# A change to a kernel

A Trainium2 kernel in raw Bass. Each change is traced through the code before it is run; then its result is given, and at the end why.

## The inputs

From the reference program:

~~~python
kernel_name = 'mk_seq_preln_d2_jaxref_r8_e3ba84'
~~~

The reference program's inputs, by name, type and shape:

~~~text
L0_attn_x: float32 [16, 512, 128]
L0_attn_Wq: float32 [128, 128]
L0_attn_bq: float32 [128]
L0_attn_Wk: float32 [128, 128]
L0_attn_bk: float32 [128]
L0_attn_Wv: float32 [128, 128]
L0_attn_bv: float32 [128]
L0_attn_Wo: float32 [128, 128]
L0_attn_bo: float32 [128]
L0_attn_m: float32 [16]
L0_ffn_gate_w: float32 [8, 128]
L0_ffn_gate_bias: float32 [8]
L0_ffn_w1: float32 [8, 128, 128]
L0_ffn_w3: float32 [8, 128, 128]
L0_ffn_w2: float32 [8, 128, 128]
L0_ffn_sw1: float32 [256, 128]
L0_ffn_sw3: float32 [256, 128]
L0_ffn_sw2: float32 [128, 256]
L1_attn_Wq: float32 [128, 128]
L1_attn_Wk: float32 [128, 128]
L1_attn_Wv: float32 [128, 128]
L1_attn_Wo: float32 [128, 128]
L1_ffn_norm_weight: float32 [128]
L1_ffn_router_weight: float32 [16, 128]
L1_ffn_router_bias: float32 [16]
L1_ffn_fc1_weight: float32 [16, 512, 128]
L1_ffn_fc1_bias: float32 [16, 512]
L1_ffn_fc2_weight: float32 [16, 128, 512]
L1_ffn_fc2_bias: float32 [16, 128]
~~~

## The kernel

This version passes the check below. Parts that the changes do not touch are left out, as marked.

~~~python
import numpy as np
import concourse.bass as bass
import concourse.mybir as mybir
from contextlib import ExitStack
F32, BF16, F16, I32, I16, U16 = (mybir.dt.float32, mybir.dt.bfloat16, mybir.dt.float16, mybir.dt.int32, mybir.dt.int16,
                                 mybir.dt.uint16)
ALU = mybir.AluOpType
ACT = mybir.ActivationFunctionType
X = mybir.AxisListType.X
P = 128
BATCH, SEQ, D = 16, 512, 128
Q = SEQ // P
TOK = BATCH * SEQ
TILES = TOK // P
HEADS, HD = 16, 8
# ... lines 16 to 23 left out
SCALE = float(1.0 / np.sqrt(HD))
MASKED = -1.0e38
PARTS = 3
QK_ROWS = PARTS * PARTS * HD
MX_ROW = QK_ROWS
K_ROWS = QK_ROWS + PARTS
FILLS = HEADS // 2 * 5
# ... lines 31 to 33 left out
def build_kernel(nc, a, out):
    ctx = ExitStack()
    with ctx:
# ... lines 37 to 53 left out
        blockdiag = sb("blockdiag", [P, HEADS, HD])
# ... lines 55 to 77 left out
        m_b = sb1("m_b", [P, HEADS])
        inv_scaling = sb1("inv_scaling", [P, HEADS])
        kv_scale = sb1("kv_scale", [P, HEADS, HD])
# ... lines 81 to 88 left out
        w_qk = sb1("w_qk", [P, 2, HD, HEADS])
# ... lines 90 to 98 left out
        n2 = sb1("n2", [P, Q, 2 * HEADS])
        rn = sb1("rn", [P, Q, 2 * HEADS])
        rt = sb1("rt", [P, Q, 2 * HEADS])
# ... lines 102 to 129 left out
        vp = sb1("vp", [P, Q, HEADS, 32])
        QT = sb1("QT", [P, HEADS, SEQ], BF16)
        KT = sb1("KT", [P, HEADS, SEQ], BF16)
        nm = sb1("nm", [P, Q, HEADS])
        nmr = sb1("nmr", [P, Q, HEADS])
        nmp = sb1("nmp", [P, 2, Q, PARTS, HEADS // 2], BF16)
        nmT = sb1("nmT", [PARTS * HEADS // 2, 2, SEQ], BF16)
# ... lines 137 to 210 left out
        names = """s_wfront s_wexperts s_wback s_cst s_one s_scal s_x s_lnf s_xres s_varf s_rsf s_T1 s_nT1 s_kvq s_kvqe s_sq
            s_kqn s_kvt s_kvm s_qT s_qnT s_kvo s_kvoc s_at0 s_x1 s_x1n s_T2 s_nT2 s_lgm s_lge s_exf s_lgx s_gates
            s_h1 s_h3 s_sil s_hh s_ym s_gd s_x1g s_x2 s_fc
            s_pad s_wqk s_lnb s_varb s_rsb s_T3 s_nT3 s_q s_k s_v s_p1 s_r1 s_p2 s_p3 s_vp s_qkw s_qk0 s_qk1 s_S s_red s_nmp s_nmt
# ... lines 215 to 218 left out
        S = {n: sem(n) for n in names}
        block = ctx.enter_context(nc.Block())
        FW, EW, BW = 16 * 11, 16 * 3, 16 * 7
# ... lines 222 to 246 left out
        def _(sp):
            sp.dma_start(xin[:], a["L0_attn_x"][0].rearrange("(q p) d -> p q d", p=P)).then_inc(S["s_x"], 16)
            for dst, src in (
# ... lines 250 to 252 left out
                (w_o0[:], a["L0_attn_Wo"]), (b_o0[:], bcast_rows(a["L0_attn_bo"], D)), (m_b[:], bcast_rows(a["L0_attn_m"], HEADS)),
                (gate_w[:], a["L0_ffn_gate_w"]), (gate_b[:], bcast_rows(a["L0_ffn_gate_bias"], E0)),
            ):
                sp.dma_start(dst, src).then_inc(S["s_wfront"], 16)
# ... lines 257 to 271 left out
            def back_dmas(b, half):
                if isinstance(b, int) and b == 0:
                    sp.wait_ge(S["s_pad"], 3)
# ... lines 275 to 277 left out
                heads = slice(half * HEADS // 2, (half + 1) * HEADS // 2)
                for shift in range(PARTS):
                    r = slice(shift * PARTS * HD, (shift + 1) * PARTS * HD)
                    for t, w, part in ((QT, 0, 0), (KT, 1, shift)):
                        rows = qk_parts[b, w, part:part + PARTS].rearrange("c (d h) t -> (c d) h t", h=HEADS)
                        sp.dma_start(t[r, heads], rows[:, heads]).then_inc(S[f"s_qk{half}"], 16)
            def max_dmas(b, half):
                sp.wait_ge(S["s_nmT"], 2 * b + half + 1)
                apart(sp)
                n = HEADS // 2
# ... lines 288 to 294 left out
            def residual_dmas(b):
                sp.wait_ge(S["s_x3"], b + 1)
                apart(sp)
                x3b = x3[:, b * Q:(b + 1) * Q] if isinstance(b, int) else x3[:, bass.ts(b, Q)]
# ... lines 299 to 301 left out
                sp.wait_ge(S["s_xres"], b)
                apart(sp)
                sp.dma_start(xin[:], a["L0_attn_x"][b].rearrange("(q p) d -> p q d", p=P)).then_inc(S["s_x"], 16)
            def both(step, b):
                step(b, 0)
                step(b, 1)
            load_x(1)
            part_dmas(0)
            both(back_dmas, 0)
            load_x(2)
            both(max_dmas, 0)
            part_dmas(1)
            both(back_dmas, 1)
            with sp.Fori(1, BATCH - 2) as i:
                load_x(i + 2)
                residual_dmas(i - 1)
                both(max_dmas, i)
                part_dmas(i + 1)
                back_dmas(i + 1, 0)
                row_dmas(i - 1)
                back_dmas(i + 1, 1)
            n = BATCH - 1
            residual_dmas(n - 2)
            both(max_dmas, n - 1)
            part_dmas(n)
            back_dmas(n, 0)
            row_dmas(n - 2)
            back_dmas(n, 1)
            residual_dmas(n - 1)
            both(max_dmas, n)
            row_dmas(n - 1)
            residual_dmas(n)
            row_dmas(n)
            sp.wait_ge(S["s_rowd"], 16 * BATCH)
            sp.wait_ge(S["s_gn"], 2)
            sp.dma_start(xn_rows.rearrange("(t p) c -> p t c", p=P)[:, :, D:], gates1[:]).then_inc(S["s_gnd"], 16)
            sp.wait_ge(S["s_idx"], 1)
            sp.dma_start(fb1[:], a["L1_ffn_fc1_bias"]).then_inc(S["s_fb"], 16)
            def weights(e, k):
                sp.dma_start(fc1[k][:], a["L1_ffn_fc1_weight"][:, e]).then_inc(S[f"s_fw{k}"], 16)
                sp.dma_start(fc2[k][:], a["L1_ffn_fc2_weight"][:, e]).then_inc(S[f"s_fw{k}"], 16)
                sp.dma_start(fb2[k][:], a["L1_ffn_fc2_bias"][e].partition_broadcast(P)).then_inc(S[f"s_fw{k}"], 16)
            weights(0, 0)
            weights(1, 1)
            with sp.Fori(1, E1 // 2) as i:
                for k in range(2):
                    sp.wait_ge(S["s_ys"], 2 * i + k - 1)
                    apart(sp)
                    weights(2 * i + k, k)
            sp.wait_ge(S["s_sc"], 16 * CC * E1)
            sp.wait_ge(S["s_x3d"], 16 * BATCH)
        @block.gpsimd
        def _(pool):
            c = [0]
            def const(ins):
                c[0] += 1
                ins.then_inc(S["s_cst"], 1)
                pool.wait_ge(S["s_cst"], c[0])
            for t in (ident, identb):
                const(pool.memset(t[:], 0.0))
                const(pool.affine_select(t[:], t[:], [[-1, P]], ALU.not_equal, 1.0, base=0, channel_multiplier=1))
            const(pool.memset(mask_q[:], 0.0))
            last_ = mask_q[:, SEQ - P:]
            const(pool.affine_select(last_, last_, [[-1, P]], ALU.is_ge, MASKED, base=0, channel_multiplier=1))
            const(pool.memset(mask_k[:], 0.0))
            const(pool.affine_select(mask_k[:], mask_k[:], [[1, P]], ALU.is_ge, MASKED, base=0, channel_multiplier=-1))
            const(pool.memset(blockdiag[:], 1.0))
            const(pool.affine_select(blockdiag[:], blockdiag[:], [[-HD, HEADS], [0, HD]], ALU.is_ge, 0.0, base=0, channel_multiplier=1))
            const(pool.affine_select(blockdiag[:], blockdiag[:], [[HD, HEADS], [0, HD]], ALU.is_ge, 0.0, base=HD - 1, channel_multiplier=-1))
            const(pool.memset(below[:], 1.0))
            const(pool.affine_select(below[:], below[:], [[1, E0], [-1, E0]], ALU.is_ge, 0.0, base=-1, channel_multiplier=0))
# ... lines 373 to 378 stand in the diff
            def add_gated(f, e):
                pool.wait_ge(S["s_gd"], ADDED * f + e + 1)
                pool.wait_ge(S["s_x1g"], ADDED * f + e)
                pool.tensor_tensor(x1[:], x1[:], gd[:, e % 2], ALU.add).then_inc(S["s_x1g"], 1)
            def max_parts(b, half):
                heads = slice(half * HEADS // 2, (half + 1) * HEADS // 2)
                done = 6 * b + 3 * half
                pool.wait_ge(S["s_red"], FILLS * b + (half + 1) * FILLS // 2)
                apart(pool)
                pool.tensor_copy(nmp[:, half, :, 0], nm[:, :, heads]).then_inc(S["s_mstep"], 1)
                pool.wait_ge(S["s_mstep"], done + 1)
                apart(pool)
                pool.tensor_tensor(nmr[:, :, heads], nm[:, :, heads], nmp[:, half, :, 0], ALU.subtract).then_inc(S["s_mstep"], 1)
                pool.wait_ge(S["s_mstep"], done + 2)
                apart(pool)
                pool.tensor_copy(nmp[:, half, :, 1], nmr[:, :, heads]).then_inc(S["s_mstep"], 1)
                pool.wait_ge(S["s_mstep"], done + 3)
                apart(pool)
                pool.tensor_tensor(nmp[:, half, :, 2], nmr[:, :, heads], nmp[:, half, :, 1], ALU.subtract).then_inc(S["s_nmp"], 1)
            def choice_constants():
                for m in range(1 - GJ, GJ):
                    if m == 1 - GJ:
                        const(pool.memset(same_e[:], 0.0))
                        const(pool.memset(earlier_e[:], 0.0))
                    const(pool.affine_select(same_e[:], same_e[:], [[-1, P]], ALU.not_equal, 1.0, base=E1 * m, channel_multiplier=1))
                    if m > 0:
                        const(pool.affine_select(earlier_e[:], earlier_e[:], [[-1, P]], ALU.not_equal, 1.0, base=E1 * m, channel_multiplier=1))
                const(pool.memset(quad[:], 1.0))
                const(pool.affine_select(quad[:], quad[:], [[-4, P // 4], [0, 4]], ALU.is_ge, 0.0, base=0, channel_multiplier=1))
                const(pool.affine_select(quad[:], quad[:], [[4, P // 4], [0, 4]], ALU.is_ge, 0.0, base=3, channel_multiplier=-1))
                pool.memset(found_high[:], -2.0 ** 15).then_inc(S["s_ec"], 1)
                pool.memset(found_low[:], 0.0).then_inc(S["s_ec"], 1)
                pool.memset(target[:], CAP - 0.5).then_inc(S["s_ec"], 1)
                pool.memset(sides[:, 0:2], 1.0).then_inc(S["s_ec"], 1)
                pool.memset(sides[:, 2:3], -1.0).then_inc(S["s_ec"], 1)
                for i in range(8):
                    pool.memset(weight[:, i:i + 1], 4.0 ** (7 - i)).then_inc(S["s_ec"], 1)
                pool.wait_ge(S["s_ec"], 13)
                pool.tensor_tensor(digit_by[:], weight[:, :, None].to_broadcast([P, 8, 3]), sides[:, None, :].to_broadcast([P, 8, 3]), ALU.mult)\
                    .then_inc(S["s_ec"], 1)
                pool.wait_ge(S["s_ec"], 14)
                pool.tensor_copy(ahead[:, :, 0], weight[:]).then_inc(S["s_ec"], 1)
                pool.tensor_tensor(ahead[:, :, 1], weight[:], weight[:], ALU.add).then_inc(S["s_ec"], 1)
                pool.wait_ge(S["s_ec"], 16)
                pool.tensor_scalar(ahead[:, :, 2], weight[:], -3.0, 0.5, ALU.mult, ALU.add).then_inc(S["s_ec"], 1)
                pool.iota(lows[:], [[-TILES, 16]], base=0, channel_multiplier=0, allow_small_or_imprecise_dtypes=True).then_inc(S["s_ec"], 1)
                pool.iota(known[:], [[0, 4], [P * TILES + P, 16]], base=-15 * (P * TILES + P), channel_multiplier=0,
                          allow_small_or_imprecise_dtypes=True).then_inc(S["s_ec"], 1)
            def x_phase(f, b, t, g):
                for e in range(U0):
                    if b is not None and e == 6:
                        max_parts(b, 0)
                    if g is not None and e == 3:
                        power(f_rs[:, 0:Q], f_ve[:, 0:Q], "s_varf", "s_rsf", 2 * g + 1)
                    if g is not None and e == 5:
                        pool.wait_ge(S["s_x"], 16 * g + 16)
                        pool.wait_ge(S["s_wfront"], FW)
                        pool.wait_ge(S["s_x1"], g)
                        pool.tensor_tensor(xres[:], xin[:], b_o0[:, None, :].to_broadcast([P, Q, D]), ALU.add).then_inc(S["s_xres"], 1)
                    if f is not None and e >= 2:
                        add_gated(f, e - 2)
                if f is not None:
                    add_gated(f, E0)
# ... lines 442 to 447 stand in the diff
                    for w in range(2):
                        pool.wait_ge(S["s_r1"], 2 * r + w + 1)
                        apart(pool)
                        pool.tensor_copy(qkp[:, w, 1], qkr[:, w]).then_inc(S["s_p2"], 1)
                        pool.wait_ge(S["s_p2"], 2 * r + w + 1)
                        pool.tensor_tensor(qkp[:, w, 2], qkr[:, w], qkp[:, w, 1], ALU.subtract).then_inc(S["s_p3"], 1)
                if t is not None:
                    power(t_rs[:], t_ve[:], "s_vart", "s_rst", 2 * t + 1)
                    power(t_rs2[:], t_ve[:], "s_vart", "s_rst", 2 * t + 2)
                if f is not None:
                    power(f_rs[:, 0:Q], f_ve[:, 0:Q], "s_varf", "s_rsf", 2 * f + 2)
                if isinstance(f, int) and f == 0:
                    choice_constants()
            looped(pool, x_phase, y_phase)
            pool.wait_ge(S["s_l1c"], BATCH)
            pool.wait_ge(S["s_rowd"], 16 * BATCH)
            pool.memset(ones[:], 1.0).then_inc(S["s_ec"], 1)
            pool.tensor_copy(tile_of[:], tcol[:, :, :, None].to_broadcast([P, 8, GJ, E1])).then_inc(S["s_ec"], 1)
            def gather(k, c):
                pool.indirect_dma_start(got[k % 2][:, c], None, xn_rows, bass.IndirectOffsetOnAxis(cur[k][:, c:c + 1], 0)).then_inc(S[f"s_got{k % 2}"], 16)
            pool.wait_ge(S["s_cnt3"], 16)
            pool.wait_ge(S["s_slT"], 1)
            pool.memset(found[:, :, :, 16:17], 0.0).then_inc(S["s_ec"], 1)
            pool.wait_ge(S["s_gnd"], 16)
            pool.wait_ge(S["s_x3d"], 16 * BATCH)
            for k in range(2):
                pool.wait_ge(S["s_cur"], k + 1)
                for c in range(CC):
                    gather(k, c)
            def pool_expert(e, k, more_rows=True):
                if more_rows:
                    pool.wait_ge(S["s_cur"], e + 3)
                    pool.wait_ge(S["s_xet"], e + 1)
                    pool.wait_ge(S["s_gatec"], e + 1)
                    apart(pool)
                    for c in range(CC):
                        gather((k + 2) % 4, c)
                pool.wait_ge(S["s_con"], e + 1)
                pool.wait_ge(S["s_sc"], 16 * CC * e)
                apart(pool)
                for c in range(CC):
                    pool.indirect_dma_start(out_rows, bass.IndirectOffsetOnAxis(cur[k][:, c:c + 1], 0), contrib[k % 2][:, c], None,
                                            compute_op=ALU.add).then_inc(S["s_sc"], 16)
            with pool.Fori(0, E1 // 4 - 1) as i:
                for k in range(4):
                    pool_expert(4 * i + k, k)
            for k in range(4):
                pool_expert(E1 - 4 + k, k, k < 2)
        def scores(pe, b, n, by_key):
            pair, f = divmod(n, 5)
            h = 2 * pair + (f // 2 if f < 4 else 0)
            bank = ba[n % 3]
            if f in (0, 2):
                groups = [(h, 3 if not by_key else 0, 0)]
            elif f in (1, 3):
                groups = [(h, 2, 0), (h, 0, 384)] if not by_key else [(h, 1, 0), (h, 3, 384)]
            else:
                groups = [(h, 1, 0), (h + 1, 1, 256)] if not by_key else [(h, 2, 0), (h + 1, 2, 256)]
            diagonal = []
            for head, blk, col in groups:
                first_ = not diagonal
                if by_key:
                    w = SEQ - blk * P
                    pe.matmul(bank[:, col:col + w], lhsT=KT[0:K_ROWS, head, blk * P:(blk + 1) * P],
                              rhs=QT[0:K_ROWS, head, blk * P:], start=first_, stop=False)
                    diagonal.append(col // P)
                else:
                    w = (blk + 1) * P
                    last = pe.matmul(bank[:, col:col + w], lhsT=QT[0:QK_ROWS, head, blk * P:(blk + 1) * P],
                                     rhs=KT[0:QK_ROWS, head, 0:w], start=first_, stop=len(groups) == 1)
                    diagonal.append((col + w) // P - 1)
# ... lines 519 to 521 left out
            if by_key or n_ > 1:
                last = pe.matmul(blocks, lhsT=identb[:], rhs=mask[:, None, :].to_broadcast([P, n_, P]), start=False, stop=True)
# ... lines 524 to 536 left out
        def _(pe):
# ... lines 538 to 605 left out
            def r_turn(r):
                if isinstance(r, int) and r == 0:
# ... lines 608 to 650 left out
            def turn_maxima(b, half):
# ... lines 652 to 657 left out
                for q in range(Q):
                    last = pe.transpose(bo[:].bitcast(BF16)[0:PARTS * HEADS // 2, q * P:(q + 1) * P],
                                        nmp[:, half, q].rearrange("p c h -> p (c h)"), identb[:])
                last.then_inc(S["s_nmt"], 1)
            def x_phase(f, b, t, g):
# ... lines 663 to 673 left out
                if isinstance(f, int) and f == 0:
# ... lines 675 to 708 left out
            def y_phase(b, f, r, t):
# ... lines 710 to 721 left out
                def outputs(k, *beside):
# ... lines 723 to 729 left out
                    for blk in range(Q):
                        for j in range(4):
                            last = pe.matmul(bo[32 * j:32 * j + 32, blk * P:], lhsT=vp[:, blk, 4 * k + j],
# ... lines 733 to 739 left out
                def if_f(step, *args):
                    if f is not None:
                        step(f, *args)
# ... lines 743 to 749 left out
                if_f(f_kvq, 0)
                fills(1, 2)
                if_f(f_kvq, 1)
# ... lines 753 to 763 left out
                if_f(f_kv)
                fills(20, 21)
                outputs(1, 22, 23, 24)
                if_f(f_kvo)
# ... lines 768 to 770 left out
                if_f(f_out)
# ... lines 772 to 777 left out
                if_f(f_turn_x1)
# ... lines 779 to 781 left out
                if_f(f_gate)
# ... lines 783 to 787 left out
            pe.wait_ge(S["s_wfront"], FW)
            pe.wait_ge(S["s_one"], 1)
# ... lines 790 to 852 left out
        def _(act):
# ... lines 854 to 856 left out
            act.wait_ge(S["s_wfront"], FW)
            act.activation(inv_scaling[:], m_b[:], ACT.Exp, scale=-1.0).then_inc(S["s_scal"], 1)
            act.wait_ge(S["s_scal"], 3)
            act.activation(inv_scaling[:], inv_scaling[:], ACT.Exp, scale=-float(np.log(SEQ))).then_inc(S["s_scal"], 1)
            def x_phase(f, b, t, g):
                if f is not None:
                    act.activation(warm[:], m_b[:, 0:1], ACT.Silu)
                for e in range(U0):
# ... lines 865 to 879 left out
                    if b is not None and e == 8:
                        copy(nmT[:, 0], bo[:].bitcast(BF16)[0:PARTS * HEADS // 2, 0:SEQ], "s_nmt", 2 * b + 1, "s_nmT")
# ... lines 882 to 886 left out
            def y_phase(b, f, r, t):
# ... lines 888 to 899 left out
                if b is not None:
                    copy(nmT[:, 1], bo[:].bitcast(BF16)[0:PARTS * HEADS // 2, 0:SEQ], "s_nmt", 2 * b + 2, "s_nmT")
# ... lines 902 to 932 left out
                if r is not None:
                    act.wait_ge(S["s_pv"], 4 * r)
                    copy(vp[:, :, :, 0:HD], facc[:].rearrange("p (q h d) -> p q h d", q=Q, h=HEADS), "s_v", r + 1, "s_vp")
            looped(act, x_phase, y_phase)
            act.wait_ge(S["s_rowd"], 16 * BATCH)
            act.wait_ge(S["s_g1x"], 1)
            act.activation(gates1[:], gates1[:], ACT.Exp).then_inc(S["s_g1e"], 1)
            high16 = keys[:].bitcast(I16).rearrange("p (w t) -> p w t", t=2)[:, :, 1]
            for first, data in ((0, high16), (8, low[:])):
                for i in range(first, first + 8):
                    act.wait_ge(S["s_cand"], i + 1)
                    act.activation(signs[:], data, ACT.Sign, bias=cand[:, 2:3], accum_out=cnts[:, 2:3]).then_inc(S["s_cnt3"], 1)
            act.wait_ge(S["s_ec"], 19)
            act.wait_ge(S["s_ramp"], 1)
            for half in range(2):
                n = slice(half * W // 8, (half + 1) * W // 8)
                tiles = ramp[:, 1, half * W // 2:(half + 1) * W // 2].rearrange("p (n e) -> p n e", e=4)
                for l in range(16):
                    last = act.activation(stairs[:, n, 1, l], tiles, ACT.Relu, bias=lows[:, l:l + 1])
                last.then_inc(S["s_hot_t"], 1)
            act.wait_ge(S["s_fb"], 16)
            def turned(e, k):
                act.activation(fb1c[k][:], fb1[:, e], ACT.Copy).then_inc(S["s_bc1"], 1)
                act.wait_ge(S["s_xet"], e + 1)
                act.activation(xe[k][:], fa[0][:], ACT.Copy, scale=norm_col[:]).then_inc(S["s_xe"], 1)
            def act_expert(e, k, more=True):
                act.wait_ge(S["s_bc1"], e + 1)
                for f in range(FC):
                    act.wait_ge(S["s_up"], FC * e + f + 1)
                    act.activation(hT[k][:, f], [fa[1], fa[2], ba[0], ba[1]][f][:], ACT.Gelu, bias=fb1c[k][:, f:f + 1]).then_inc(S["s_hT"], 1)
                if more:
                    turned(e + 1, 1 - k)
            turned(0, 0)
            with act.Fori(0, E1 // 2 - 1) as i:
                act_expert(2 * i, 0)
                act_expert(2 * i + 1, 1)
            act_expert(E1 - 2, 0)
            act_expert(E1 - 1, 1, False)
        @block.vector
        def _(dve):
            class Steps:
                def __init__(self, name, per_batch):
                    self.sem, self.per, self.n, self.b, self.paired = S[name], per_batch, 0, 0, False
                def start(self, b):
                    assert self.n in (0, self.per), self.n
                    self.b, self.n = b, 0
                def __call__(self, ins, wait=True):
                    self.n += 1
                    ins.then_inc(self.sem, 1)
                    if wait:
                        dve.wait_ge(self.sem, self.b * self.per + self.n)
                        apart(dve)
                def last(self):
                    dve.wait_ge(self.sem, self.b * self.per + self.n)
                    apart(dve)
                def halves(self, op):
                    for half in range(2):
                        if self.paired or half:
                            dve.wait_ge(self.sem, self.b * self.per + self.n - 1)
                            apart(dve)
                        self.n += 1
                        op(slice(half * Q // 2, (half + 1) * Q // 2)).then_inc(self.sem, 1)
                    self.paired = True
                def join(self):
                    self.paired = False
                    dve.wait_ge(self.sem, self.b * self.per + self.n)
                    apart(dve)
            fc, rc, tc = Steps("s_fc", 59), Steps("s_rstep", 8), Steps("s_tc", 11)
            def stats(step, x, st, mv):
                for q in range(Q):
                    step(dve.bn_stats(st[:, q], x[:, q]), q == Q - 1)
                for q in range(Q):
                    step(dve.bn_aggr(mv[:, q], st[:, q]), q == Q - 1)
            def center(dst, x, mv, rs, done):
# ... lines 1007 to 1025 stand in the diff
                stats(fc, xin, f_st, f_mv)
                dve.tensor_scalar(f_ve[:, 0:Q], f_mv[:, :, 1], EPS, None, ALU.add).then_inc(S["s_varf"], 1)
            def f_center(f):
                dve.wait_ge(S["s_rsf"], 2 * f + 1)
                center(lambda q: f_n[:, q], xin, f_mv, f_rs, "s_lnf")
            def f_bias(f, half):
                for q in range(2 * half, 2 * half + 2):
                    dve.wait_ge(S["s_kvq"], Q * f + q + 1)
                    dve.tensor_tensor(kvq[:, q], fa[(q + 1) % 3][:, 0:3 * D], b_kvq[:], ALU.add).then_inc(S["s_kvqe"], 1)
            def f_l2(f):
                dve.wait_ge(S["s_sq"], f + 1)
                fc.halves(lambda q: dve.tensor_reduce(n2[:, q], sq[:, q].rearrange("p q (g d) -> p (q g) d", d=HD), X, ALU.add))
                fc.halves(lambda q: dve.tensor_scalar(n2[:, q], n2[:, q], L2_EPS_SQ, None, ALU.max))
                fc.halves(lambda q: dve.tensor_scalar(rn[:, q].bitcast(I32), n2[:, q].bitcast(I32), -0.5, float(0x5F3759DF), ALU.mult, ALU.add))
                f_newton(1)
            def f_newton(steps):
                for _ in range(steps):
                    fc.halves(lambda q: dve.scalar_tensor_tensor(rt[:, q], n2[:, q], -0.5, rn[:, q], ALU.mult, ALU.mult))
                    fc.halves(lambda q: dve.tensor_tensor(rt[:, q], rt[:, q], rn[:, q], ALU.mult))
                    fc.halves(lambda q: dve.scalar_tensor_tensor(rn[:, q], rt[:, q], 1.5, rn[:, q], ALU.add, ALU.mult))
            def f_scale(f):
                f_newton(2)
                fc.join()
                for w in range(2):
                    heads = kvq[:, :, 2 * w * D:(2 * w + 1) * D].rearrange("p q (h d) -> p q h d", d=HD)
                    last = dve.tensor_tensor(heads, heads, rn[:, :, w * HEADS:(w + 1) * HEADS, None].to_broadcast([P, Q, HEADS, HD]), ALU.mult)
                last.then_inc(S["s_kqn"], 1)
            def f_kvm(f):
                dve.wait_ge(S["s_kvt"], f + 1)
                dve.tensor_tensor(kvm[:], fa[2][:, 0:P], kv_scale[:].rearrange("p h d -> p (h d)"), ALU.mult).then_inc(S["s_kvm"], 1)
            def f_x1(f):
                dve.wait_ge(S["s_at0"], f + 1)
                dve.wait_ge(S["s_xres"], f + 1)
                dve.tensor_tensor(x1[:], fa[2][:].rearrange("p (q d) -> p q d", q=Q), xres[:], ALU.add).then_inc(S["s_x1"], 1)
                dve.wait_ge(S["s_x1"], f + 1)
                apart(dve)
                stats(fc, x1, f_st, f_mv)
                dve.tensor_scalar(f_ve[:, 0:Q], f_mv[:, :, 1], EPS, None, ALU.add).then_inc(S["s_varf"], 1)
                dve.wait_ge(S["s_rsf"], 2 * f + 2)
                center(lambda q: f_n[:, q], x1, f_mv, f_rs, "s_x1n")
            def f_logits(f):
                dve.wait_ge(S["s_lgm"], f + 1)
                dve.tensor_copy(lg[:], fa[1][:, 0:Q * E0].rearrange("p (q e) -> p q e", q=Q)).then_inc(S["s_lge"], 1)
                dve.wait_ge(S["s_lge"], f + 1)
                fc(dve.tensor_reduce(lm[:], lg[:], X, ALU.max))
                dve.tensor_tensor(lg[:], lg[:], lm[:, :, None].to_broadcast([P, Q, E0]), ALU.subtract).then_inc(S["s_lgx"], 1)
            def f_gates(f):
                dve.wait_ge(S["s_exf"], f + 1)
                bc = lambda t, q: t[:, q, :, None].to_broadcast([P, Q // 2, E0, E0])
                fc.halves(lambda q: dve.tensor_reduce(ls[:, q], sc[:, q], X, ALU.add))
                fc.halves(lambda q: dve.reciprocal(ls[:, q], ls[:, q]))
                fc.halves(lambda q: dve.tensor_tensor(sc[:, q], sc[:, q], ls[:, q, None].to_broadcast([P, Q // 2, E0]), ALU.mult))
                fc.halves(lambda q: dve.tensor_tensor(bs[:, q], sc[:, q], gate_b[:, None, :].to_broadcast([P, Q // 2, E0]), ALU.add))
                others = lambda q: bs[:, q, None, :].to_broadcast([P, Q // 2, E0, E0])
                fc.halves(lambda q: dve.tensor_tensor(eq[:, q], others(q), bc(bs, q), ALU.is_equal))
                fc.halves(lambda q: dve.tensor_tensor(gt[:, q], others(q), bc(bs, q), ALU.is_gt))
            def f_rank(f):
                fc.halves(lambda q: dve.tensor_tensor(eq[:, q], eq[:, q], below[:, None].to_broadcast([P, Q // 2, E0, E0]), ALU.mult))
                fc.halves(lambda q: dve.tensor_tensor(gt[:, q], gt[:, q], eq[:, q], ALU.add))
                fc.halves(lambda q: dve.tensor_reduce(rank[:, q], gt[:, q], X, ALU.add))
                fc.join()
                dve.scalar_tensor_tensor(gates[:], rank[:], TOPK - 0.5, sc[:], ALU.is_lt, ALU.mult).then_inc(S["s_gates"], 1)
            def product(f, e):
                dve.wait_ge(S["s_sil"], U0 * f + e + 1)
                dve.wait_ge(S["s_h3"], U0 * f + e + 1)
                dve.wait_ge(S["s_ym"], U0 * f + max(e - 1, 0))
                dve.tensor_tensor(hh[:, e % 2], sil[:, e % 2], fa[1][:], ALU.mult).then_inc(S["s_hh"], 1)
            def maxima(b, n):
                pair, f = divmod(n, 5)
                h, bank = 2 * pair + (f // 2 if f < 4 else 0), ba[n % 3]
                dve.wait_ge(S["s_S"], FILLS * b + n + 1)
# ... lines 1097 to 1105 left out
            def norm(b, k):
                dve.wait_ge(S["s_tr"], 4 * b + k + 1)
                o4 = bo[:].rearrange("p (q j r) -> p q j r", q=Q, j=4)
                dve.reciprocal(rden[:], o4[:, :, :, HD]).then_inc(S["s_rden"], 1)
                dve.wait_ge(S["s_rden"], 4 * b + k + 1)
                dve.tensor_tensor(ao[:, :, 4 * k * HD:4 * (k + 1) * HD].rearrange("p q (j d) -> p q j d", d=HD),
                                  o4[:, :, :, 0:HD], rden[:, :, :, None].to_broadcast([P, Q, 4, HD]), ALU.mult).then_inc(S["s_norm"], 1)
            def x3_of(b):
                return x3[:, b * Q:(b + 1) * Q] if isinstance(b, int) else x3[:, bass.ts(b, Q)]
# ... lines 1115 to 1120 left out
                dve.wait_ge(S["s_x3"], t + 1)
                apart(dve)
                stats(tc, x3_of(t), t_st, t_mv)
                dve.tensor_scalar(t_ve[:], t_mv[:, :, 1], EPS, None, ALU.add).then_inc(S["s_vart"], 1)
            def t_square(t):
                dve.wait_ge(S["s_rst"], 2 * t + 1)
                tc(dve.tensor_tensor(t_ve[:], t_mv[:, :, 1], t_rs[:], ALU.mult))
                tc(dve.tensor_tensor(t_ve[:], t_ve[:], t_rs[:], ALU.mult))
                dve.tensor_scalar(t_ve[:], t_ve[:], EPS, None, ALU.add).then_inc(S["s_vart"], 1)
            def t_row(t):
                dve.wait_ge(S["s_rst"], 2 * t + 2)
                tc(dve.tensor_tensor(t_sc[:], t_rs[:], t_rs2[:], ALU.mult))
                dve.wait_ge(S["s_rowd"], 16 * t)
                center(lambda q: row[:, q, 0:D], x3_of(t), t_mv, t_sc, "s_row")
            def t_logits(t):
                dve.wait_ge(S["s_l1"], t + 1)
                lb = logits_flat[:, t * Q:(t + 1) * Q] if isinstance(t, int) else logits_flat[:, bass.ts(t, Q)]
                dve.tensor_tensor(lb, facc[:, 0:Q * E1].rearrange("p (q e) -> p q e", q=Q),
                                  router_b[:, None, :].to_broadcast([P, Q, E1]), ALU.add).then_inc(S["s_l1c"], 1)
            def x_phase(f, b, t, g):
                if b is not None:
                    for n in range(first):
                        maxima(b, n)
                if t is not None:
                    norm(t, 3)
                for e in range(U0):
                    if f is not None:
                        product(f, e)
                    if t is not None and e == 3:
                        t_x3(t)
                    if g is not None and e == 2:
                        f_norm(g)
                    if g is not None and e == 8:
                        f_center(g)
                    if b is not None:
                        for n in fills_of[e]:
                            maxima(b, n)
                if f is not None:
                    dve.wait_ge(S["s_ym"], U0 * f + U0)
                    dve.wait_ge(S["s_x1g"], ADDED * f + ADDED)
                    dve.tensor_tensor(x3_of(f), facc[:].rearrange("p (q d) -> p q d", q=Q), x1[:], ALU.add).then_inc(S["s_x2"], 1)
            def r_norm(r):
                rc.start(r)
                if isinstance(r, int) and r == 0:
                    dve.wait_ge(S["s_wback"], BW)
                    for w, t in enumerate((w_q1, w_k1)):
                        dve.tensor_copy(w_qk[:, w], t[:].rearrange("p (h d) -> p d h", d=HD)).then_inc(S["s_wqk"], 1)
                dve.wait_ge(S["s_x2"], r + 1)
                apart(dve)
                stats(rc, x3_of(r), b_st, b_mv)
                dve.tensor_scalar(b_ve[:], b_mv[:, :, 1], EPS, None, ALU.add).then_inc(S["s_varb"], 1)
            def r_center(r):
                dve.wait_ge(S["s_rsb"], r + 1)
                center(lambda q: b_n[:, q], x3_of(r), b_mv, b_rs, "s_lnb")
            def r_rest(r, w):
                dve.wait_ge(S["s_p1"], 2 * r + w + 1)
                dve.tensor_tensor(qkr[:, w], facc[:], qkp[:, w, 0], ALU.subtract).then_inc(S["s_r1"], 1)
            def outputs(b, k):
                dve.wait_ge(S["s_pv"], 4 * b + k + 1)
                dve.tensor_copy(oT[:], bo[:]).then_inc(S["s_oT"], 1)
            def y_phase(b, f, r, t, rest=False):
                def if_b(step, k):
                    if b is not None:
                        step(b, k)
                def if_f(step, *w):
                    if f is not None:
                        step(f, *w)
                def if_r(step, *w):
                    if r is not None:
                        step(r, *w)
                def if_t(step):
# ... lines 1192 to 1201 stand in the diff
                if_r(r_rest, 0)
                if_f(f_scale)
                if_b(outputs, 0)
                if_r(r_rest, 1)
                if_t(t_stats)
                if_b(norm, 0)
                if_f(f_kvm)
                if_t(t_square)
                if_t(t_row)
                if_b(outputs, 1)
                if_b(norm, 1)
                if_f(f_x1)
                if_b(outputs, 2)
                if_t(t_logits)
                if_b(norm, 2)
                if_f(f_logits)
                if_f(f_gates)
                if_f(f_rank)
                if_b(outputs, 3)
            def y_whole(b, f, r, t):
# ... lines 1222 to 1227 stand in the diff
            x_phase(1, 0, None, 2)
            y_whole(0, 2, 1, None)
            x_phase(2, 1, 0, 3)
            y_phase(1, 3, 2, 0)
            with dve.Fori(2, BATCH - 2) as i:
                y_phase(i - 1, i + 1, i, i - 2, True)
                x_phase(i + 1, i, i - 1, i + 2)
                y_phase(i, i + 2, i + 1, i - 1)
            n = BATCH - 1
            y_phase(n - 2, n, n - 1, n - 3, True)
            x_phase(n, n - 1, n - 2, None)
            y_whole(n - 1, None, n, n - 2)
            x_phase(None, n, n - 1, None)
            y_whole(n, None, None, n - 1)
            x_phase(None, None, n, None)
            y_whole(None, None, None, n)
            dve.wait_ge(S["s_l1c"], BATCH)
            dve.wait_ge(S["s_rowd"], 16 * BATCH)
            dve.tensor_copy(logits_gj[:].rearrange("p g (j e) -> p g j e", j=GJ),
                            logits_flat[:].rearrange("p (j g) e -> p g j e", g=8)).then_inc(S["s_gj"], 1)
            gs = Steps("s_fs", 5)
            gs.start(0)
            gs(dve.tensor_reduce(gmax[:], logits_flat[:], X, ALU.max))
            dve.tensor_tensor(gates1[:], logits_flat[:], gmax[:, :, None].to_broadcast([P, TILES, E1]), ALU.subtract).then_inc(S["s_g1x"], 1)
            ks = Steps("s_keys", 5)
            ks.start(0)
            ks(dve.tensor_reduce(own4[:], ident[:].rearrange("p (h e) -> p e h", e=4), X, ALU.add))
            dve.wait_ge(S["s_LTt"], 1)
            ks(dve.tensor_scalar(LT[:, 0:512], fa[0][:], 0.0, None, ALU.add), False)
            ks(dve.tensor_scalar(LT[:, 512:], fa[1][:], 0.0, None, ALU.add))
            dve.wait_ge(S["s_ec"], 19)
            LOW31 = 2 ** 31 - 1
            ks(dve.tensor_scalar(half_i[:], LT[:].bitcast(I32), 31, LOW31, ALU.arith_shift_right, ALU.bitwise_and))
            ks(dve.tensor_tensor(keys[:], LT[:].bitcast(I32), half_i[:], ALU.bitwise_xor))
            high16 = keys[:].bitcast(I16).rearrange("p (w t) -> p w t", t=2)[:, :, 1]
            unsigned_low = keys[:].bitcast(U16).rearrange("p (w t) -> p w t", t=2)[:, :, 0]
            sr = Steps("s_sr", 44)
            sr.start(0)
            def next_base(key, i):
                sr(dve.scalar_tensor_tensor(base3[:], sides[:], key[:], ahead[:, i], ALU.mult, ALU.add))
            def digits(first, data, key):
                for i in range(8):
                    if i == 0:
                        dve.tensor_copy(cand[:], base3[:]).then_inc(S["s_cand"], 1)
                    else:
                        dve.scalar_tensor_tensor(cand[:], digit_by[:, i - 1], digit[:], base3[:], ALU.mult, ALU.add).then_inc(S["s_cand"], 1)
                    dve.wait_ge(S["s_cand"], first + i + 1)
                    for k in range(2):
                        last = dve.tensor_scalar(passed[:, k], data, cand[:, k:k + 1], None, ALU.is_ge, ALU.add, accum_out=cnts[:, k:k + 1])
                    last.then_inc(S["s_cnt"], 1)
                    if i > 0:
                        sr(dve.scalar_tensor_tensor(key[:], digit[:], 4.0 ** (8 - i), key[:], ALU.mult, ALU.add))
                    if i < 7:
                        next_base(key, i + 1)
                    dve.wait_ge(S["s_tot"], first + i + 1)
                    sr(dve.scalar_tensor_tensor(okm[:], fa[2][:, 0:3], 0.0, targets[:], ALU.add, ALU.is_ge, accum_out=digit[:]))
                sr(dve.scalar_tensor_tensor(key[:], digit[:], 1.0, key[:], ALU.mult, ALU.add))
            def set_targets():
                dve.tensor_scalar(targets[:, 0:2], sides[:, 0:2], target[:], None, ALU.mult).then_inc(S["s_set"], 1)
                dve.tensor_scalar(targets[:, 2:3], target[:], 2.0, -float(TOK), ALU.mult, ALU.add).then_inc(S["s_set"], 1)
            set_targets()
            next_base(found_high, 0)
            digits(0, high16, found_high)
            ls_ = Steps("s_low", 2)
            ls_.start(0)
            dve.tensor_scalar(passed[:, 0], high16, found_high[:], None, ALU.is_gt, ALU.add, accum_out=cnt[:]).then_inc(S["s_gth"], 1)
            next_base(found_low, 0)
            dve.wait_ge(S["s_gth"], 1)
            apart(dve)
            ls_(dve.scalar_tensor_tensor(low[:], high16, found_high[:], unsigned_low, ALU.is_equal, ALU.mult))
            dve.wait_ge(S["s_gthc"], 1)
            ls_(dve.scalar_tensor_tensor(target[:], fa[2][:, 0:1], -1.0, target[:], ALU.mult, ALU.add))
# ... lines 1300 to 1316 left out
            ec(dve.tensor_tensor_scan(above_at[:], ones[:], above_t[:], offs[:, 0:1], ALU.mult, ALU.add))
            dve.tensor_tensor(above_at[:], above_at[:], above_t[:], ALU.mult).then_inc(S["s_rc"], 1)
            ec(dve.tensor_tensor_scan(equal_at[:], ones[:], equal_t[:], offs[:, 3:4], ALU.mult, ALU.add))
            dve.tensor_tensor(equal_at[:], equal_at[:], equal_t[:], ALU.mult).then_inc(S["s_rc"], 1)
# ... lines 1321 to 1326 left out
            dve.scalar_tensor_tensor(ramp[:, 1], low4[:], float(TILES), tile_of[:].rearrange("p g j e -> p (g j e)"), ALU.mult, ALU.add)\
               .then_inc(S["s_ramp"], 1)
            sl(dve.tensor_scalar(hi[:], slot16[:], -16, None, ALU.bitwise_and), False)
            sl(dve.tensor_scalar(ramp[:, 0], low4[:], float(P), pcol[:], ALU.mult, ALU.add))
# ... lines 1331 to 1341 left out
            gs(dve.tensor_tensor(own, own, picked[:], ALU.mult))
            gs(dve.tensor_reduce(gsum[:], gates1[:], X, ALU.add))
            gs(dve.scalar_tensor_tensor(gsum[:], gsum[:], 0.0, gsum[:], ALU.is_le, ALU.add))
            dve.reciprocal(gsum[:], gsum[:]).then_inc(S["s_gn"], 1)
            dve.wait_ge(S["s_gn"], 1)
            dve.tensor_tensor(gates1[:], gates1[:], gsum[:, :, None].to_broadcast([P, TILES, E1]), ALU.mult).then_inc(S["s_gn"], 1)
            dve.wait_ge(S["s_list"], 1)
            for q, bank in enumerate([ba[0], ba[1], ba[2], bo]):
                dve.tensor_tensor(diag[:, q], bank[:, 0:P].rearrange("p (w l e) -> p w l e", w=2, e=4),
                                  own4[:, None, None, :].to_broadcast([P, 2, 16, 4]), ALU.mult).then_inc(S["s_diag"], 1)
# ... lines 1352 to 1357 left out
            dve.scalar_tensor_tensor(part_sum[:], parts[:, :, 1], float(P), parts[:, :, 0], ALU.mult, ALU.add).then_inc(S["s_found"], 1)
# ... lines 1359 to 1361 left out
            dve.tensor_tensor(idx_own[:], idx[:, :, None, :].to_broadcast([P, 4, 4, 16]), own4[:, None, :, None].to_broadcast([P, 4, 4, 16]), ALU.mult)\
               .then_inc(S["s_idx"], 1)
            dve.wait_ge(S["s_quad"], 1)
            dve.tensor_tensor(idx_quad[:], fa[2][:, 0:256].rearrange("p (x l c) -> p x c l", l=4, c=CC),
                              own4[:, None, None, :].to_broadcast([P, E1, CC, 4]), ALU.mult).then_inc(S["s_lists"], 1)
            dve.wait_ge(S["s_lists"], 1)
            dve.tensor_reduce(idx_pc[:], idx_quad[:], X, ALU.add).then_inc(S["s_lists"], 1)
            def dve_expert(e, k, refill=True):
# ... lines 1370 to 1373 left out
                dve.tensor_tensor(ysum[k % 2][:], ba[2][:].rearrange("p (c d) -> p c d", c=CC), fb2[k % 2][:, None, :].to_broadcast([P, CC, D]), ALU.add)\
# ... lines 1375 to 1377 left out
                if not isinstance(e, int) or e >= 2:
                    dve.wait_ge(S["s_sc"], 16 * CC * (e - 1))
                    apart(dve)
                dve.tensor_tensor(contrib[k % 2][:], ysum[k % 2][:], gate[k % 2][:, :, None].to_broadcast([P, CC, D]), ALU.mult).then_inc(S["s_con"], 1)
# ... lines 1382 to 1427 left out
~~~

## The check

Each version is built for the chip and then run in the instruction-level simulator with its race detector on. The run must end, and the outputs must be finite and agree with the reference within bounds. A version can fail by a data race, a semaphore race, a deadlock, NaN or inf, wrong values, a read of memory that it has not written, or a refusal by the build. The simulator fills memory that was never written with NaN and refuses most reads of bytes that still belong to an earlier tile.

## Change 1, to the kernel above

~~~diff
--- before.py
+++ after.py
@@ -373,6 +373,7 @@
             const(pool.iota(pcol[:], [[1, 1]], base=0, channel_multiplier=1, allow_small_or_imprecise_dtypes=True))
             const(pool.iota(tcol[:], [[1, 8], [8, GJ]], base=0, channel_multiplier=0, allow_small_or_imprecise_dtypes=True))
             pool.memset(mhalf[:], -0.5).then_inc(S["s_one"], 1)
+            pool.wait_ge(S["s_one"], 1)
             def power(dst, src, ready, done, count):
                 pool.wait_ge(S[ready], count)
                 pool.tensor_tensor(dst, src, mhalf[:, 0:src.shape[-1]], ALU.pow).then_inc(S[done], 1)
@@ -442,6 +443,11 @@
                 if b is not None:
                     max_parts(b, 1)
             def y_phase(b, f, r, t):
+                if isinstance(f, int) and f == 0:
+                    pool.memset(vp[:], 0.0).then_inc(S["s_pad"], 1)
+                    pool.memset(KT[64:96], 1.0).then_inc(S["s_pad"], 1)
+                    pool.wait_ge(S["s_pad"], 2)
+                    pool.memset(vp[:, :, :, HD:HD + 1], 1.0).then_inc(S["s_pad"], 1)
                 if r is not None:
                     power(b_rs[:], b_ve[:], "s_varb", "s_rsb", r + 1)
                 if r is not None:
@@ -1007,19 +1013,6 @@
                 for q in range(Q):
                     last = dve.tensor_scalar(dst(q), x[:, q], mv[:, q, 0:1], rs[:, q:q + 1], ALU.subtract, ALU.mult)
                 last.then_inc(S[done], 1)
-            dve.memset(vp[:], 0.0).then_inc(S["s_pad"], 1)
-            dve.memset(KT[64:96], 1.0).then_inc(S["s_pad"], 1)
-            dve.wait_ge(S["s_pad"], 2)
-            dve.memset(vp[:, :, :, HD:HD + 1], 1.0).then_inc(S["s_pad"], 1)
-            dve.wait_ge(S["s_wfront"], FW)
-            dve.wait_ge(S["s_scal"], 1)
-            dve.tensor_scalar(inv_scaling[:], inv_scaling[:], 1.0, None, ALU.add).then_inc(S["s_scal"], 1)
-            dve.wait_ge(S["s_scal"], 2)
-            dve.reciprocal(inv_scaling[:], inv_scaling[:]).then_inc(S["s_scal"], 1)
-            dve.wait_ge(S["s_scal"], 4)
-            dve.wait_ge(S["s_one"], 1)
-            dve.tensor_tensor(kv_scale[:], blockdiag[:], inv_scaling[:, :, None].to_broadcast([P, HEADS, HD]), ALU.mult).then_inc(S["s_scal"], 1)
-            dve.wait_ge(S["s_scal"], 5)
             def f_norm(f):
                 fc.start(f)
                 dve.wait_ge(S["s_x"], 16 * f + 16)
@@ -1192,10 +1185,10 @@
                     if t is not None:
                         step(t)
                 if not rest:
+                    if_f(f_bias, 0)
                     if_r(r_norm)
-                    if_f(f_bias, 0)
+                    if_f(f_bias, 1)
                     if_r(r_center)
-                    if_f(f_bias, 1)
                     return
                 fc.b = f
                 if_f(f_l2)
@@ -1222,6 +1215,15 @@
                 y_phase(b, f, r, t)
                 y_phase(b, f, r, t, True)
             x_phase(None, None, None, 0)
+            dve.wait_ge(S["s_wfront"], FW)
+            dve.wait_ge(S["s_scal"], 1)
+            dve.tensor_scalar(inv_scaling[:], inv_scaling[:], 1.0, None, ALU.add).then_inc(S["s_scal"], 1)
+            dve.wait_ge(S["s_scal"], 2)
+            dve.reciprocal(inv_scaling[:], inv_scaling[:]).then_inc(S["s_scal"], 1)
+            dve.wait_ge(S["s_scal"], 4)
+            dve.wait_ge(S["s_one"], 1)
+            dve.tensor_tensor(kv_scale[:], blockdiag[:], inv_scaling[:, :, None].to_broadcast([P, HEADS, HD]), ALU.mult).then_inc(S["s_scal"], 1)
+            dve.wait_ge(S["s_scal"], 5)
             y_whole(None, 0, None, None)
             x_phase(0, None, None, 1)
             y_whole(None, 1, 0, None)
~~~

### Trace

1. The diff by hunk.
- Pool, after the `mhalf` memset: adds `pool.wait_ge(S["s_one"], 1)`.
- Pool `y_phase` at `f == 0`: adds memsets of `vp`, `KT[64:96]` and `vp[:, :, :, HD:HD + 1]`, with three `s_pad` increments and a wait for 2.
- DVE preamble: removes those memsets and the `inv_scaling`/`kv_scale` block (`s_wfront`, `s_scal`, `s_one`).
- DVE `y_phase`, first part: the order becomes `f_bias 0`, `r_norm`, `f_bias 1`, `r_center`.
- DVE main: the scaling block returns after `x_phase(None, None, None, 0)`.

2. The new Pool wait. `s_one` gets its one printed increment from Pool's own memset just above, so the wait is always met. It also orders `mhalf` before the first `power` that reads it.

3. Waits that leave DVE's start. They are `s_wfront >= FW`, `s_scal` 1, 2, 4, 5, `s_one >= 1` and `s_pad >= 2`. `x_phase(None, None, None, 0)` now runs without them. With `f`, `b`, `t` None it runs `f_norm(0)` at e == 2 and `f_center(0)` at e == 8. `f_norm` waits `s_x >= 16`, reads `xin`, writes `f_st`, `f_mv`, `f_ve`. `f_center` waits `s_rsf >= 1`, reads `xin`, `f_mv`, `f_rs`, writes `f_n`. Does either read a front weight, `blockdiag` or `vp`? The printed lines read none. `f_bias` reads `b_kvq` later, behind the moved `s_wfront` wait.

4. `s_scal` by count. ACT makes 1, DVE makes 2 and 3, ACT waits 3 and makes 4, DVE makes 5. Each increment follows a wait on the one before, so every value has a single source. Can the later DVE position close a cycle? ACT now stalls at `act.wait_ge(S["s_scal"], 3)` until DVE finishes `f_center(0)`. That needs `s_rsf >= 1`, from Pool's `power(..., "s_varf", "s_rsf", 2 * g + 1)` at e == 3, which needs only `s_varf >= 1` from DVE's `f_norm(0)`. ACT is nowhere on that chain. `kv_scale` is read in `f_kvm(0)`, after `dve.wait_ge(S["s_scal"], 5)`.

5. Pool memsets, legality and neighbours. All three targets are SBUF. `KT[64:96]` starts at partition 64 and covers 32 partitions of 16 × 512 bf16. The first two memsets touch different tensors. The third overlaps the first on `vp`, and `pool.wait_ge(S["s_pad"], 2)` stands between them; 2 needs both completions. The block runs once provided `looped` calls `y_phase` with the integer 0; `looped` is left out, but the same function already tests `isinstance(f, int) and f == 0` for `choice_constants`.

6. `KT` writers. With QK_ROWS = 72, `back_dmas` writes rows 0–24, 24–48, 48–72, so rows 64–71 overlap the memset. `sp.wait_ge(S["s_pad"], 3)` at b == 0 orders them. Can Pool be stuck behind SP? Before the block, Pool's x_phase with g = 0 waits `s_varf >= 1`, `s_x >= 16`, `s_wfront`, `s_x1 >= 0`, all issued before `back_dmas(0)`. PE's score matmuls read `KT[0:75]` after the `s_qk` DMAs, hence after the memset.

7. `vp` writers and readers. ACT at r = 0 copies `vp[:, :, :, 0:HD]` after `s_pv >= 0` and `s_v >= 1`; no printed ACT line waits on `s_pad`. Before the change DVE waited `s_pad >= 2` ahead of all its work, and ACT sat downstream of DVE. Is there a chain now? Pool waits `s_pad >= 2`, then runs `power(..., "s_rsf", 2 * f + 2)` for f = 0, making `s_rsf` 2. DVE's `f_x1(0)` waits `s_rsf >= 2`, and later makes `s_x2` and `s_lnb` for r = 0. PE's V projection works from that normalised batch; its waits are left out. So `memset(vp[:], 0.0)` precedes ACT's copy along that chain. The third memset writes column 8, disjoint from columns 0–7. PE reads `vp[:, blk, 4 * k + j]` for b = 0 only after scores that depend on the DMAs behind `s_pad >= 3`.

8. The reorder in DVE's `y_phase`. New order for (b, f, r): wait `s_kvq >= 4f+1, 4f+2`, then `s_x2 >= r+1`, then `s_kvq >= 4f+3, 4f+4`, then `s_rsb >= r+1`. Each step reads and writes what it did before: `kvq`, `fa[(q + 1) % 3]` against `x3`, `b_st`, `b_mv`, `b_ve`, `b_n`. These sets are disjoint. `s_x2 >= r+1` comes from DVE's own preceding x_phase: r = 0 from `x_phase(0, ...)`, r = 15 from `x_phase(n, ...)`. `s_kvqe` still counts q = 0..3 in order.

9. Can the reorder deadlock? `f_bias(f, 0)` now precedes `s_varb` and, at f = 1, r = 0, `s_wqk`. `f_bias(f, 1)` now precedes `s_lnb`. A cycle forms if PE waits on `s_lnb` or `s_wqk` before `f_kvq`. The printed PE order is `if_f(f_kvq, 0)`, `fills(1, 2)`, `if_f(f_kvq, 1)`, at the head of its y_phase. `fills`, from fill 3 on, depends on ACT's exps of batch b. Lines 743 to 749 ahead of `f_kvq 0` are left out and would decide it. Bank reuse inside `f_kvq`: q = 3 uses `fa[1]` again after q = 0, needing `s_kvqe >= 4f+1`, which now arrives earlier. At r = 15, f is None and only the r steps run; at f = 0, r is None.

10. Weighing. No printed line shows a fault. The riskiest new access is Pool's `memset(vp[:], 0.0)` against ACT's copy into `vp`, closed by `pool.wait_ge(S["s_pad"], 2)` ahead of the `s_rsf` increment that DVE awaits. The remaining risk is a cycle through PE's omitted waits. The forecast is a pass.

Verdict before the run: it passes the check (chance of passing: 80 in 100).

### Result

The version failed with a data race.

~~~text
RaceCondition: Serialization hazard (Pool instruction with Q7 core 4 writing SBUF partitions 64-79 then Pool instruction with Q7 core 0 writing SBUF partitions 64-79): the earlier instruction is Pool instruction #24 and engine Pool is only synchronized with Pool instructions through #21 when the current instruction issues; two Q7 cores both reading, or both writing, the same 16 SBUF partitions at the same time can corrupt data and hang the Pool engine (seen on trn2 hardware). Make the Pool engine wait for the earlier instruction's completion before it issues the current one.
Earlier instruction:
I-439 :  PL Memset out=[dt.float32@vp_set:[[2048, 128], [1, 2048]]] mode=Const constant=0  update:S[s_pad]++1
Current instruction:
I-440 :  PL Memset out=[dt.bfloat16@KT_set+524288:[[8192, 32], [1, 8192]]] mode=Const constant=16256  update:S[s_pad]++1
~~~

## Trying a fix

The message names two Pool memsets. I-439, instruction #24, is `pool.memset(vp[:], 0.0)`; I-440 is `pool.memset(KT[64:96], 1.0)`. Q7 cores are counted from the operand's start partition, 16 partitions each. `vp` starts at 0, so its partitions 64-79 belong to core 4; `KT[64:96]` starts at 64, so the same partitions belong to core 0. Core 0 may start the second memset while core 4 still writes. Different tensors, which step 5 relied on, do not help. Pool is synchronized only through #21, because `pool.wait_ge(S["s_pad"], 2)` follows both. The added `KT` memset set this off. Pool must see `vp`'s completion first: a wait for `s_pad` 1 between them. The existing wait for 2 already protects the third memset. No other printed Pool compute operand starts above partition 0.

~~~diff
--- before.py
+++ after.py
@@ -446,4 +446,5 @@
                 if isinstance(f, int) and f == 0:
                     pool.memset(vp[:], 0.0).then_inc(S["s_pad"], 1)
+                    pool.wait_ge(S["s_pad"], 1)
                     pool.memset(KT[64:96], 1.0).then_inc(S["s_pad"], 1)
                     pool.wait_ge(S["s_pad"], 2)
~~~

The wait holds `KT`'s memset until #24 has completed on every core, and each core has by then finished its earlier work. Only that memset makes `s_pad` 1, and the later increments follow the wait, so it cannot deadlock or race on the count. The total stays 3 for SP. What remains is a second fault that this one hid, likely in left-out PE or ACT waits once ordered by DVE's preamble. A pass is more likely. Chance of passing: 82 in 100.

The patched version passed the check.

The run confirms that one wait on `vp`'s memset, placed before `KT`'s, cures the fault; the patched version was not run on a chip. All three memsets stay on Pool. The scaling block keeps its later place on DVE, and `y_phase` keeps its new order. It gives up only the overlap of the first two memsets. The forecast's hidden fault behind left-out lines was a guess, and none appeared.

## Why change 1 failed

The rule that decides the case comes from the message: two Q7 cores must not both write, or both read, the same 16 partitions at once, whatever tensors they touch. The Trainium skill's "GPSIMD Engine Reference" agrees that consecutive Pool instructions are no barrier between cores. In the passing kernel the same pair ran on DVE, which has no Q7 cores. The message reports corruption and hangs seen on trn2.

The trace in hindsight. Step 5 visited the pair and closed it with "The first two memsets touch different tensors." It assumed that disjoint bytes make neighbouring Pool instructions independent, as if Pool were one engine in lockstep. The same step noted that `KT[64:96]` "starts at partition 64 and covers 32 partitions", but used that for legality only.

The printed code carried the sign. The move from `dve.memset` to `pool.memset` put an operand with a non-zero start partition directly behind a 128-partition write over the same partitions. Pool's `const` helper waits after every instruction it issues; the moved lines had no such wait between the first two.

Step 10's "No printed line shows a fault" is false, since both memsets are printed in the diff with no wait between them. The step ranked `vp` against ACT's copy as the riskiest access and missed this one. The counts in steps 4, 6 and 8 recount correctly. Step 9's remark on what `fills` depends on rested on unprinted lines.

To carry over. When instructions move to Pool, compare the start partitions and ranges of their operands with those of Pool instructions that may still be running, not only their tensors. Where two writes, or two reads, reach the same 16 partitions through different Q7 cores, as a write from partition 64 does behind a write from partition 0 over all 128, Pool must wait for the earlier instruction's completion before it issues the later one.
